# Two conditioned layers: NF4 LoRA feed-forward, then top-one mixture of experts

A Trainium2 kernel in raw Bass, and a series of changes to it. Each change is traced through the code, then its result is given.

The first half convolves the input, decodes 4-bit weights as sums of ramps with a low-rank term, runs the feed-forward layer and leaves its rows in `acc`. The second half mixes channels per batch, gates the 2048 rows to 8 experts, and lets the vector and tensor engines sort them into a `table` of `NS` = 23 tiles of 128 rows, `start` holding each expert's first tile. For each tile the gpsimd queue gathers rows into `zg` and `xg`, and the tensor engine transposes those in `zg` and multiplies them by the expert's weights in `KT` = 8 chunks. The sync queue keeps two experts in the halves of `wraw`; the scalar engine copies each chunk to `whr`, the vector engine subtracts the remainder into `wlr` (four slots each), and `three` multiplies the parts. Counting semaphores order all of it: `tiles_ready` for the tables, `whr_ready` and `wlr_ready` for conversion, `chunk_mm` for slots, and `wlr_ready` at `done`, a count loaded from `through`, for the reuse of a `wraw` half.

## The inputs

The reference program's inputs, by name, type and shape:

~~~text
x: float32 [32, 64, 1024]
cond_128: float32 [32, 128]
fside_S_0: float32 [64]
L0_cond_weight: float32 [64, 16, 9]
L0_cond_c_weight: float32 [64, 128]
L0_ffn_w_up_codes: int32 [2818048]
L0_ffn_w_up_absmax: float32 [44032]
L0_ffn_b_up: float32 [2752]
L0_ffn_w_up_lora_a: float32 [1024, 16]
L0_ffn_w_up_lora_b: float32 [16, 2752]
L0_ffn_w_down_codes: int32 [2818048]
L0_ffn_w_down_absmax: float32 [44032]
L0_ffn_b_down: float32 [1024]
L0_ffn_w_down_lora_a: float32 [2752, 16]
L0_ffn_w_down_lora_b: float32 [16, 1024]
L1_cond_W0: float32 [128, 128]
L1_cond_b0: float32 [128]
L1_cond_W1: float32 [128, 128]
L1_cond_b1: float32 [128]
L1_cond_W2: float32 [128, 8]
L1_cond_b2: float32 [8]
L1_cond_weight: float32 [8, 64, 64, 1]
L1_cond_bias_k: float32 [8, 64]
L1_ffn_gate_w: float32 [8, 1024]
L1_ffn_gate_b: float32 [8]
L1_ffn_expert_w: float32 [8, 1024, 1024]
L1_ffn_expert_b: float32 [8, 1024]
~~~

## The kernel

This version passes the check below. Parts that the changes do not touch are left out, as marked.

~~~python
from contextlib import ExitStack
import concourse.bass as bass
import numpy as np
from concourse import mybir
F32 = mybir.dt.float32
F32R = mybir.dt.float32r
I32 = mybir.dt.int32
U32 = mybir.dt.uint32
ALU = mybir.AluOpType
ACT = mybir.ActivationFunctionType
AX = mybir.AxisListType
P = 128
B, CH, L = 32, 64, 1024
GROUPS, TAPS = 4, 9
GC = CH // GROUPS
J = P // GC
MB = L // J + 1
N = B * CH
HID = 2752
NT = -(-HID // P)
UNITS = NT // 2
CHUNK = 512
NC = N // CHUNK
CB = CHUNK // CH
JOBS = NC * UNITS
WT = 4 * UNITS
KT = L // P
R = 16
RS = 32
RK = 3 * RS
E = 8
TILES = N // P
CT = TILES // NC
HB = B // 2
LATE = 24
GQ = 32
ST = P
TABLES = 8
NS = (N + E * (ST - 1)) // ST
NSP = NS + 1
SC = NS * ST // P
WIN = 4
ONEHOT = 5
EMPTY = 1 << 20
# ... lines 45 to 48 left out
def nf4_terms():
    f, terms = NF4.astype(np.float64), []
    for sign, near in ((1, 8), (-1, 7)):
        slope = base = 0.0
        side = []
        for n in range(4):
            c = near + 2 * sign * n
            new_slope = sign * (f[c + sign] - f[c])
            new_base = f[c] - new_slope * c
            side.append((sign, float(sign * (new_slope - slope)), float((base - new_base) / (new_slope - slope))))
            slope, base = new_slope, new_base
        terms += side[::-1]
    return terms
def wait(eng, sem, value):
    if isinstance(value, int) and value <= 0:
        return
    eng.wait_ge(sem, value)
def rounds(eng, n, last=False):
    yield 0
    with eng.Fori(1, n - last) as i:
        yield i
    if last:
        yield n - 1
def program(nc, x_nat, x_conv, toep, cond_t, ctx_w_t, chan_bias, codes_up, codes_dn, am_up, am_dn, bias_up,
            lora_tab, lora_up_b, lora_dn_at, w0, b0, w1, b1, w2, b2, kern, kern_b, gate_t, gate_b, gate_pick,
            exp_w, exp_b, out):
    TERMS = nf4_terms()
    NCH = len(TERMS) - 1
    ctx = ExitStack()
    with ctx:
        def sem(name):
            return ctx.enter_context(nc.semaphore(name))
        def sb(stack, name, shape, dt=F32):
            return stack.enter_context(nc.sbuf_tensor(name, shape, dt))
        bd_dram = nc.dram_tensor("batch_kernels", (B, CH, CH), F32, kind="Internal").ap()
        x1_dram = nc.dram_tensor("x1_parts", (NC, KT, P, 2 * CHUNK), F32, kind="Internal").ap()
        z_dram = nc.dram_tensor("z_rows", (N, L), F32, kind="Internal").ap()
        x_dram = nc.dram_tensor("x_rows", (N, L), F32, kind="Internal").ap()
# ... lines 87 to 196 left out
        loads = sb(moe, "loads", [P, 2, NSP], I32)
        through = sb(moe, "through", [P, E], I32)
        zidx = sb(moe, "zidx", [P, 2], I32)
        xidx = sb(moe, "xidx", [P, 4], I32)
        moe.close()
        pair = [ctx.enter_context(nc.psum_tensor(f"pair{i}", [P, 1024], F32)) for i in range(4)]
# ... lines 203 to 229 left out
        x_stored = [sem(f"x_stored{i}") for i in range(2)]
        iotas, route_const, route_dve, route_mm, row_ready, slot_mm, table_ready, tiles_ready = (sem(n) for n in (
            "iotas", "route_const", "route_dve", "route_mm", "row_ready", "slot_mm", "table_ready", "tiles_ready"))
        zidx_ready, xidx_ready = sem("zidx_ready"), sem("xidx_ready")
        zg_in = [sem(f"zg_in{i}") for i in range(2)]
        xg_in = [sem(f"xg_in{i}") for i in range(4)]
        xb_in = [sem(f"xb_in{i}") for i in range(4)]
        wraw_in = [[sem(f"wraw_in{b}{i}") for i in range(KT)] for b in range(2)]
        whr_ready, wlr_ready, chunk_mm = sem("whr_ready"), sem("wlr_ready"), sem("chunk_mm")
        tr_mm, zth_ready, ztl_ready, y_ready = sem("tr_mm"), sem("zth_ready"), sem("ztl_ready"), sem("y_ready")
        out_done = [sem(f"out_done{i}") for i in range(4)]
        act_passed, pool_passed, dve_passed = sem("act_passed"), sem("pool_passed"), sem("dve_passed")
        def whole(n):
            return wf[:, n // 4 % 2, n % 4]
        def high_part(n):
            return wh[:, 1 - n // 4 % 2, n % 4]
        def low_part(n):
            return wl[:, n // 4 % 2, n % 4]
        block = ctx.enter_context(nc.Block())
        MLP_CONSTS = 10
        @block.sync
        def _(sp):
# ... lines 252 to 254 left out
            def load_pair(p):
                wait(sp, conv_mm, 2 * p - 6)
                sp.dma_start(xcv[2 * p // LATE][p % 4][:], x_conv[:, 2 * p:2 * p + 2]).then_inc(xcv_in[p % 4], 16)
            def load_codes(i, n):
                wait(sp, term_ready, i * (8 * NCH) + NCH * (n - 1))
                src = codes_up if n % 4 < 2 else codes_dn
                sp.dma_start(codes[:, n % 2], src[bass.ds(i * 4 + 2 * (n // 4) + n % 2, 1)].rearrange(
                    "a p n -> p (a n)")).then_inc(codes_in[n % 2], 16)
            def load_lora(i, n):
                wait(sp, lora_ready, i * 8 + n)
                src = lora_up_b if n % 4 < 2 else lora_dn_at
                sp.dma_start(lora_raw[:], src[bass.ds(i * 4 + 2 * (n // 4) + n % 2, 1)].rearrange(
                    "a r n -> (a r) n")).then_inc(lora_in, 16)
            def load_scales(i, n):
                t = i * 4 + 2 * (n // 4) + n % 2
                wait(sp, scaled, i * 8 + n)
                if n % 4 < 2:
                    sp.dma_start(am[:, 0:P].rearrange("p (o n) -> p o n", o=1), am_up[bass.ds(t, 1)].rearrange(
                        "a k (o n) -> (a k) o n", o=1).broadcast_to([16, 8, P])).then_inc(am_in, 16)
                else:
                    sp.dma_start(am[:], am_dn[bass.ds(t, 1)].rearrange("a k (o n) -> (a k) o n", o=1)
                                 .broadcast_to([2, 64, L])).then_inc(am_in, 16)
# ... lines 277 to 316 left out
            for i in rounds(sp, UNITS // 2, last=True):
                for k in range(8):
                    if not isinstance(i, int) or i == 0 or k < 7:
                        load_codes(i, k + 5)
                    load_scales(i, k + 4)
                    if not isinstance(i, int) or i == 0 or k < 7:
                        load_lora(i, k + 5)
                    if not isinstance(i, int) or i > 0 or k + 2 >= NC:
                        load_x1(i, k + 2)
            load_x1(UNITS // 2, 2)
            load_x1(UNITS // 2, 3)
            for t in range(TILES):
                sp.wait_ge(acc_added, TILES * (UNITS - 1) + t + 1)
                sp.dma_start(x_dram[t * P:(t + 1) * P], acc[:, t]).then_inc(x_stored[t % 2], 16)
            sp.wait_ge(bdg_zero, 1)
            sp.dma_start(gts[:], gate_t).then_inc(gts_in, 16)
            for i in rounds(sp, TILES // 2):
                for k in range(2):
                    wait(sp, z_mm, i * 2 + k - 1)
                    for c in range(2):
                        sp.dma_start(bdg[c * CH:(c + 1) * CH, k, c * CH:(c + 1) * CH], bd_dram[bass.ds(
                            i * 4 + 2 * k + c, 1)].rearrange("a p n -> p (a n)")).then_inc(bdg_in[k], 16)
            def load_expert(e):
                for kt in range(KT):
                    if e > 1:
                        sp.wait_ge(wraw_in[e % 2][kt], 16 * (e // 2 + e % 2))
                    sp.dma_start(wraw[:, e % 2, kt], exp_w[e, :, kt]).then_inc(wraw_in[e % 2][kt], 16)
            for kt in range(KT):
                sp.sem_inc(wraw_in[1][kt], 16)
            load_expert(0)
            load_expert(1)
            sp.wait_ge(tiles_ready, TABLES)
            for e in range(2, E):
                done = sp.value_load(through[0:1, e - 1:e], min_val=1, max_val=NS * KT + 1)
                sp.wait_ge(wlr_ready, done)
                load_expert(e)
        @block.gpsimd
        def _(pool):
            last_row = pool.to_reg(N - 1)
            nc.gpsimd.memset(ident[:], 0.0).then_inc(ident_ready, 1)
            nc.gpsimd.memset(ones[:], 1.0).then_inc(ones_ready, 1)
            pool.wait_ge(ident_ready, 1)
            nc.gpsimd.affine_select(out=ident[:], in_=ident[:], compare_op=ALU.not_equal, fill=1.0, base=0,
                                    pattern=[[-1, P]], channel_multiplier=1).then_inc(ident_ready, 1)
            def store_x1(c):
                pool.wait_ge(x1l_ready, CB * (c + 1))
                for kt in range(KT):
                    pool.dma_start(x1_dram[c, kt], stages[c][:, kt].rearrange("p s t -> p (s t)").bitcast(F32)
                                   ).then_inc(x1_stored[c], 16)
            def load_rows(c):
                for t in range(CT * c, CT * (c + 1)):
                    pool.dma_start(acc[:, t], x_nat[t * P:(t + 1) * P]).then_inc(acc_in[c], 16)
            store_x1(0)
            store_x1(1)
            pool.wait_ge(agg_ready, 8)
            pool.dma_start(bd_dram.rearrange("b i o -> b (i o)"), aggs[:]).then_inc(aggs_stored, 16)
            store_x1(2)
            pool.wait_ge(up_mm, 2)
            pool.wait_ge(x1_stored[1], 16 * KT)
            load_rows(0)
            load_rows(1)
            store_x1(3)
            pool.wait_ge(up_mm, 3)
            pool.wait_ge(x1_stored[2], 16 * KT)
            load_rows(2)
            load_rows(3)
            pool.wait_ge(scaled, WT)
            pool.wait_ge(ab_mm, WT)
            nc.gpsimd.memset(bdg[:], 0.0).then_inc(bdg_zero, 1)
            pool.wait_ge(acc_added, TILES * UNITS)
            nc.gpsimd.iota(iota_i[:], [[1, P]], base=0, channel_multiplier=0).then_inc(iotas, 1)
            nc.gpsimd.iota(tokid[:], [[P, TILES]], base=1, channel_multiplier=1).then_inc(iotas, 1)
            nc.gpsimd.memset(tri[:], 1.0).then_inc(iotas, 1)
            nc.gpsimd.memset(oh[:, 0:WIN], 0.0).then_inc(iotas, 1)
            pool.wait_ge(iotas, 4)
            nc.gpsimd.affine_select(out=tri[:], in_=tri[:], compare_op=ALU.is_gt, fill=0.0, base=0,
                                    pattern=[[1, P]], channel_multiplier=-1).then_inc(iotas, 1)
            for i in rounds(pool, TILES // 2):
                for k in range(2):
                    wait(pool, z_ready, i * 2 + k + 1)
                    pool.dma_start(z_dram[bass.ds(i * 2 * P + k * P, P)], z32[:, k]).then_inc(z_stored[k], 16)
            pool.wait_ge(table_ready, 1)
            pool.wait_ge(tiles_ready, TABLES)
            for k in range(2):
                pool.wait_ge(z_stored[k], 16 * TILES // 2)
                pool.wait_ge(x_stored[k], 16 * TILES // 2)
            def gather_z(i, s):
                wait(pool, tr_mm, i * 4 + s - 1)
                pool.sem_inc(pool_passed, 1)
                nc.gpsimd.tensor_copy(zidx[:, s % 2:s % 2 + 1], table[:, bass.ds(i * 4 + s, 1)]).then_inc(zidx_ready, 1)
                wait(pool, zidx_ready, i * 4 + s + 1)
                pool.sem_inc(pool_passed, 1)
                pool.indirect_dma_start(zg[:, s % 2], None, z_dram, bass.IndirectOffsetOnAxis(zidx[:, s % 2:s % 2 + 1], 0),
                                        bounds_check=last_row, oob_is_err=False).then_inc(zg_in[s % 2], 16)
            def gather_x(i, s):
                wait(pool, out_done[s % 4], i * 16 + 16 * (s // 4))
                pool.sem_inc(pool_passed, 1)
                nc.gpsimd.tensor_copy(xidx[:, s % 4:s % 4 + 1], table[:, bass.ds(i * 4 + s, 1)]).then_inc(xidx_ready, 1)
                wait(pool, xidx_ready, i * 4 + s + 1)
                pool.sem_inc(pool_passed, 1)
                pool.indirect_dma_start(xg[:, s % 4], None, x_dram, bass.IndirectOffsetOnAxis(xidx[:, s % 4:s % 4 + 1], 0),
                                        bounds_check=last_row, oob_is_err=False).then_inc(xg_in[s % 4], 16)
            def add_bias(i, s):
                e = pool.value_load(eti[0:1, bass.ds(i * 4 + s, 1)], min_val=0, max_val=E - 1)
                wait(pool, xg_in[s % 4], i * 16 + 16 * (s // 4 + 1))
                pool.sem_inc(pool_passed, 1)
                pool.dma_start(xg[:, s % 4], exp_b[bass.ds(e, 1)].broadcast_to([P, L]), accum_op=ALU.add
                               ).then_inc(xb_in[s % 4], 16)
            def scatter(i, s):
                wait(pool, y_ready, i * 4 + s + 1)
                pool.sem_inc(pool_passed, 1)
                pool.indirect_dma_start(out, bass.IndirectOffsetOnAxis(xidx[:, s % 4:s % 4 + 1], 0), xg[:, s % 4], None,
                                        bounds_check=last_row, oob_is_err=False).then_inc(out_done[s % 4], 16)
            def tile(i, s):
                left = NS if not isinstance(i, int) else NS - 4 * i - s
                if left > 2:
                    gather_z(i, s + 2)
                    add_bias(i, s + 2)
                scatter(i, s)
                if left > 3:
                    gather_x(i, s + 3)
# ... lines 438 to 442 left out
            add_bias(0, 1)
            for i in rounds(pool, NS // 4):
                for s in range(4):
                    tile(i, s)
            for s in range(NS % 4):
                tile(NS // 4, s)
            for k in range(4):
                pool.wait_ge(out_done[k], 16 * len(range(k, NS, 4)))
        @block.scalar
        def _(act):
# ... lines 453 to 470 left out
            def aggregated(j):
                act.wait_ge(agg_mm, j + 1)
                nc.scalar.activation(aggs[:, j * 512:(j + 1) * 512], bank[j % 2][0:B], ACT.Copy).then_inc(agg_ready, 1)
            def look(out, n, m):
                sign, scale, bend = TERMS[m]
                return nc.scalar.activation(out, codes[:, n % 2], ACT.Relu, scale=scale, bias=-scale * bend)
            def head(i, n):
                act.wait_ge(codes_in[n % 2], i * 64 + 16 * (n // 2 + 1))
                unit = n // 4 - 2
                if isinstance(i, int) and i == 0 and n == 4:
                    act.wait_ge(conv_mm, B)
                if n % 4 < 2:
                    wait(act, up_mm, i * 8 + 4 * unit + 4)
                else:
                    wait(act, dn_mm, i * 32 + 4 * (4 * unit + 4))
                look(whole(n), n, 0).then_inc(head_ready, 1)
            def ramps(i, n, terms):
                for m in terms:
                    e = NCH * n + m - 1
                    wait(act, term_added, i * (8 * NCH) + e - 1)
                    look(term[:, e % 2], n, m).then_inc(term_ready, 1)
            def lora_high(i, n):
                act.wait_ge(lora_in, i * 128 + 16 * (n + 1))
                wait(act, ab_mm, i * 8 + n - 1)
                nc.scalar.activation(lora_t[:, n % 2], lora_raw[:], ACT.Copy).then_inc(lora_high_ready, 1)
            def high(i, n):
                act.wait_ge(w_ready, i * 8 + n + 1)
                nc.scalar.activation(high_part(n), whole(n), ACT.Copy).then_inc(wh_ready, 1)
            def relu(i, q):
                act.wait_ge(up_mm, i * 8 + q + 1)
                act.sem_inc(act_passed, 1)
                for s in range(2):
                    nc.scalar.activation(bank[s], bank[s], ACT.Relu,
# ... lines 504 to 508 left out
            def conv_high(k):
                c, col = k // CB, k % CB * CH
                act.wait_ge(conv_mm, k + 1)
                nc.scalar.activation(stages[c][:, :, 0, col:col + CH], bank[4 + k % 4].rearrange("p (j o) -> p j o", j=J),
                                     ACT.Copy).then_inc(x1h_ready, 1)
# ... lines 514 to 572 left out
            high(UNITS // 2, 3)
            for k in range(3):
                relu(UNITS // 2, k + 1)
            act.wait_ge(aggb_ready, 2)
            def z_bias(i, p):
                act.wait_ge(z_mm, i * 2 + p + 1)
                wait(act, z_stored[p % 2], i * 16 + 16 * (p // 2))
                wait(act, z_tr, i * 2 + p - 1)
                nc.scalar.activation(z32[:, p % 2], pair[2 * (p % 2)][:], ACT.Identity,
                                     bias=aggb[:, bass.ds(i * 2 + p, 1)]).then_inc(z_ready, 1)
            z_bias(0, 0)
            z_bias(0, 1)
            for i in rounds(act, TILES // 2 - 1):
                for k in range(2):
                    z_bias(i, k + 2)
            def z_high(i, s):
                act.wait_ge(tr_mm, i * 4 + s + 1)
                wait(act, chunk_mm, i * 32 + KT * (s - 1))
                nc.scalar.activation(zth[:, s % 2], pair[2 + s % 2][:].rearrange("p (k s) -> p k s", k=KT),
                                     ACT.Copy).then_inc(zth_ready, 1)
            def convert_high(i, s):
                load = [act.value_load(loads[0:1, b, bass.ds(i * 4 + s, 1)], min_val=16, max_val=8 * E + 16) for b in range(2)]
                buf = act.value_load(side[0:1, bass.ds(i * 4 + s, 1)], min_val=0, max_val=1)
                for kt in range(KT):
                    for b in range(2):
                        act.wait_ge(wraw_in[b][kt], load[b])
                    wait(act, chunk_mm, i * 32 + KT * s + kt - 3)
                    nc.scalar.activation(whr[:, kt % 4], wraw[:, bass.ds(buf, 1), kt].rearrange("p a n -> p (a n)"),
                                         ACT.Copy).then_inc(whr_ready, 1)
                    if kt == 5 and not (isinstance(i, int) and 4 * i + s == NS - 1):
                        z_high(i, s + 1)
            for k in range(2):
                act.wait_ge(x_stored[k], 16 * TILES // 2)
            act.wait_ge(tiles_ready, TABLES)
            z_high(0, 0)
            for i in rounds(act, NS // 4):
                for s in range(4):
                    convert_high(i, s)
            for s in range(NS % 4):
                convert_high(NS // 4, s)
        @block.vector
        def _(dve):
            def perceptron(step):
                if step == 0:
                    dve.wait_ge(mlp_mm, 3)
                    nc.vector.reduce_max(satt[:, 2 * E + 2:2 * E + 3], bank[1][0:B, 0:E], AX.X).then_inc(mlp_dve, 1)
                    dve.wait_ge(mlp_dve, 1)
                    nc.vector.tensor_scalar(satt[:, 2 * E:2 * E + 1], satt[:, 2 * E + 2:2 * E + 3], -1.0, None,
                                            ALU.mult).then_inc(mlp_dve, 1)
                elif step == 1:
                    dve.wait_ge(mlp_act, 3)
                    nc.vector.reciprocal(satt[:, 2 * E + 3:2 * E + 4], satt[:, 2 * E + 1:2 * E + 2]).then_inc(mlp_dve, 1)
                    dve.wait_ge(mlp_dve, 3)
                    nc.vector.tensor_scalar(satt[:, E:2 * E], satt[:, 0:E], satt[:, 2 * E + 3:2 * E + 4], None,
                                            ALU.mult).then_inc(mlp_dve, 1)
                elif step == 2:
                    dve.wait_ge(mlp_mm, 4)
                    nc.vector.tensor_copy(att_t[:], bank[0][0:E, 0:B]).then_inc(att_ready, 1)
                else:
                    dve.wait_ge(aggb_mm, 1)
                    for c in range(2):
                        rows = slice(64 * c, 64 * c + 64)
                        nc.vector.tensor_copy(aggb[rows, :], bank[1][rows, 0:B].rearrange(
                            "p (q c) -> p q c", c=2)[:, :, c]).then_inc(aggb_ready, 1)
            dve.wait_ge(ident_ready, 2)
            nc.vector.tensor_tensor(mask[:], ident[:, 0:B], ident[:, B:2 * B], ALU.add).then_inc(mask_ready, 1)
            dve.wait_ge(ctx_split, 1)
            nc.vector.tensor_tensor(ctxp[B:2 * B], bank[3][B:2 * B, 0:CH], ctxp[B:2 * B], ALU.subtract).then_inc(ctx_split, 1)
            dve.wait_ge(ctx_split, 2)
            dve.wait_ge(mask_ready, 1)
            def context(first, last):
                dst, at = (ctxd[0], first) if first < LATE else (ctxd[1], first - LATE)
                n = last - first
                nc.vector.tensor_tensor(dst[:, at:at + n], ctxp[:].rearrange("p (b o) -> p b o", b=1).broadcast_to([P, n, CH]),
                                        mask[:, first:last].rearrange("p (b o) -> p b o", o=1).broadcast_to([P, n, CH]),
                                        ALU.mult).then_inc(ctxd_ready, 1)
            context(0, CB)
            context(CB, LATE)
            def add_ramps(i, n, terms):
                for m in terms:
# ... lines 653 to 656 left out
                    else:
                        dve.wait_ge(term_added, i * (8 * NCH) + e)
                    op = ALU.add if TERMS[m][0] > 0 else ALU.subtract
                    nc.vector.tensor_tensor(whole(n), whole(n), term[:, e % 2], op).then_inc(term_added, 1)
            def scale(i, n):
                dve.wait_ge(am_in, i * 128 + 16 * (n + 1))
                dve.wait_ge(term_added, i * (8 * NCH) + NCH * (n + 1))
                if n % 4 < 2:
                    tile = whole(n).rearrange("p (k n) -> p k n", n=P)
                    by = am[:, 0:P].rearrange("p (o n) -> p o n", o=1).broadcast_to([P, KT, P])
                else:
                    tile, by = whole(n), am[:]
                nc.vector.tensor_tensor(tile, tile, by, ALU.mult).then_inc(scaled, 1)
            def add_lora(i, n):
                dve.wait_ge(ab_mm, i * 8 + n + 1)
                dve.wait_ge(scaled, i * 8 + n + 1)
                nc.vector.tensor_tensor(whole(n), whole(n), pair[1][:], ALU.add).then_inc(w_ready, 1)
            def lora_low(i, n):
                dve.wait_ge(lora_high_ready, i * 8 + n + 1)
                nc.vector.tensor_tensor(lora_t[2 * RS:RK, n % 2], lora_raw[2 * RS:RK], lora_t[2 * RS:RK, n % 2],
                                        ALU.subtract).then_inc(lora_ready, 1)
            def low(i, n):
                dve.wait_ge(wh_ready, i * 8 + n + 1)
                nc.vector.tensor_tensor(low_part(n), whole(n), high_part(n), ALU.subtract).then_inc(wl_ready, 1)
            def hidden_low(i, q):
                dve.wait_ge(hh_ready, i * 8 + q + 1)
                h = 2 * (q % 2)
                nc.vector.tensor_tensor(hl[:, h:h + 2], pair[0][:].rearrange("p (s t) -> p s t", s=2), hh[:, h:h + 2],
                                        ALU.subtract).then_inc(hl_ready, 1)
            def add_down(i, q, j):
                dve.wait_ge(dn_mm, i * 32 + 4 * q + j + 1)
                if isinstance(i, int) and i == 0 and q < NC:
                    dve.wait_ge(acc_in[q], 16 * CT)
                else:
                    dve.wait_ge(acc_added, i * 32 + 4 * (q - NC) + j + 1)
                a = acc[:, CT * (q % NC) + j]
                nc.vector.tensor_tensor(a, a, pair[2 + j % 2][:], ALU.add).then_inc(acc_added, 1)
            def conv_low(k):
                c, col = k // CB, k % CB * CH
                dve.wait_ge(x1h_ready, k + 1)
                nc.vector.tensor_tensor(stages[c][:, :, 1, col:col + CH], bank[4 + k % 4].rearrange("p (j o) -> p j o", j=J),
                                        stages[c][:, :, 0, col:col + CH], ALU.subtract).then_inc(x1l_ready, 1)
# ... lines 699 to 789 left out
            def by_tile(row):
                return row.rearrange("p (o e) -> p o e", o=1).broadcast_to([P, TILES, E])
            def by_entry(column, entries):
                return column.rearrange("p (t o) -> p t o", o=1).broadcast_to([P, column.shape[1], entries])
# ... lines 794 to 796 left out
            dve.wait_ge(route_const, 2)
            nc.vector.tensor_scalar(rising[:], iota_f[:, 0:E], -1.0, float(E), ALU.mult, ALU.add).then_inc(route_const, 1)
            nc.vector.tensor_scalar(room[:], iota_f[:, 0:TILES], float(ST), None, ALU.mult).then_inc(route_const, 1)
            nc.vector.tensor_tensor(before[:], by_entry(iota_f[:, 0:E], E),
                                    iota_f[:, 0:E].rearrange("p (o e) -> p o e", o=1).broadcast_to([P, E, E]),
                                    ALU.is_gt).then_inc(route_const, 1)
            dve.wait_ge(route_const, 5)
            def z_copied(i, k):
                dve.wait_ge(z_tr, i * 2 + k + 1)
                wait(dve, gate_mm, i * 2 + k)
                nc.vector.tensor_copy(zt[:], pair[1][:]).then_inc(zt_ready, 1)
            def logit(i, k):
                dve.wait_ge(gate_mm, i * 2 + k + 1)
                dve.sem_inc(dve_passed, 1)
                nc.vector.tensor_scalar(lt[:, bass.ds(i * 2 * P + k * P, P)], bank[6 + k][:, 0:P], gbs[:, 0:1], None,
                                        ALU.add).then_inc(lt_ready, 1)
            for i in rounds(dve, TILES // 2):
                for k in range(2):
# ... lines 815 to 817 left out
            def link(ins):
                step[0] += 1
                ins.then_inc(route_dve, 1)
                dve.wait_ge(route_dve, step[0])
# ... lines 822 to 826 left out
            link(nc.vector.tensor_tensor(own, logits[:], by_entry(peak[:], E), ALU.is_equal))
            link(nc.vector.tensor_tensor(own, own, by_tile(rising[:]), ALU.mult))
            link(nc.vector.reduce_max(peak[:], own, AX.X))
            link(nc.vector.tensor_tensor(own, own, by_entry(peak[:], E), ALU.is_equal))
            link(nc.vector.reduce_sum(ohs[:], own.rearrange("p t e -> p e t"), AX.X))
            dve.wait_ge(route_mm, 1)
            near = bank[1][:, 0:P].rearrange("p (t e) -> p t e", e=E)
            link(nc.vector.tensor_copy(run[:], near))
            link(nc.vector.tensor_tensor(place[:], bank[0][:, 0:P].rearrange("p (t e) -> p t e", e=E), run[:], ALU.add))
            for j in range(WIN, TILES, WIN):
                link(nc.vector.tensor_tensor(place[:, j:TILES], place[:, j:TILES], run[:, 0:TILES - j], ALU.add))
            dve.wait_ge(route_mm, 2)
            link(nc.vector.tensor_tensor(more[:], by_entry(bank[2][:, 0:E], TILES),
                                         room[:].rearrange("p (o e) -> p o e", o=1).broadcast_to([P, E, TILES]), ALU.is_gt))
            link(nc.vector.reduce_sum(ntl[:], more[:], AX.X))
            link(nc.vector.tensor_tensor(earlier[:], before[:], ntl[:].rearrange("p (o e) -> p o e", o=1).broadcast_to([P, E, E]),
                                         ALU.mult))
            link(nc.vector.reduce_sum(start[:], earlier[:], AX.X))
            link(nc.vector.scalar_tensor_tensor(out=place[:], in0=by_tile(start[:]), scalar=float(ST), in1=place[:],
                                                op0=ALU.mult, op1=ALU.add))
            link(nc.vector.tensor_tensor(place[:], place[:], own, ALU.mult))
            link(nc.vector.reduce_sum(slotf[:], place[:], AX.X))
            link(nc.vector.tensor_copy(sloti[:, 0], slotf[:]))
            nc.vector.tensor_single_scalar(sloti[:, 1], sloti[:, 0], P - 1, ALU.bitwise_and)
            link(nc.vector.tensor_single_scalar(sloti[:, 2], sloti[:, 0], P.bit_length() - 1, ALU.arith_shift_right))
            link(nc.vector.tensor_copy(slotp[:], sloti[:, 1:3]))
            link(nc.vector.tensor_tensor(atcol[:], by_entry(slotp[:, 1], SC),
                                         iota_f[:, 0:SC].rearrange("p (o c) -> p o c", o=1).broadcast_to([P, TILES, SC]),
                                         ALU.is_equal))
            link(nc.vector.tensor_tensor(atcol[:], atcol[:], by_entry(token[:], SC), ALU.mult))
            for t in range(0, TILES, CT):
                nc.vector.tensor_tensor(atrow[:, t:t + CT], by_entry(slotp[:, 0, t:t + CT], P),
                                        iota_f[:].rearrange("p (o r) -> p o r", o=1).broadcast_to([P, CT, P]),
                                        ALU.is_equal).then_inc(row_ready, 1)
            link(nc.vector.tensor_tensor(past[:, :, 0:E - 1],
                                         start[:, 1:E].rearrange("p (o e) -> p o e", o=1).broadcast_to([P, NSP, E - 1]),
                                         by_entry(iota_f[:, 0:NSP], E - 1), ALU.is_le))
            link(nc.vector.reduce_sum(etf[:], past[:, :, 0:E - 1], AX.X))
            nc.vector.tensor_scalar(through[:], start[:], float(KT), 1.0, ALU.mult, ALU.add).then_inc(tiles_ready, 1)
            nc.vector.tensor_copy(eti[:], etf[:]).then_inc(tiles_ready, 1)
            dve.wait_ge(tiles_ready, 2)
            nc.vector.tensor_single_scalar(side[:], eti[:], 1, ALU.bitwise_and).then_inc(tiles_ready, 1)
            dve.wait_ge(tiles_ready, 3)
            nc.vector.tensor_copy(sidef[:], side[:]).then_inc(tiles_ready, 1)
            dve.wait_ge(tiles_ready, 4)
            nc.vector.tensor_tensor(loaded[:, 0], etf[:], sidef[:], ALU.subtract).then_inc(tiles_ready, 1)
            nc.vector.tensor_tensor(loaded[:, 1], etf[:], sidef[:], ALU.add).then_inc(tiles_ready, 1)
            dve.wait_ge(tiles_ready, 6)
            for b in range(2):
                nc.vector.tensor_scalar(loads[:, b], loaded[:, b], 8.0, 16.0, ALU.mult, ALU.add).then_inc(tiles_ready, 1)
            dve.wait_ge(slot_mm, 1)
            link(nc.vector.tensor_scalar(empty[:], bank[3][:, 0:SC], 0.0, float(EMPTY), ALU.is_equal, ALU.mult))
            nc.vector.scalar_tensor_tensor(out=table[:], in0=bank[3][:, 0:SC], scalar=-1.0, in1=empty[:], op0=ALU.add,
                                           op1=ALU.add).then_inc(table_ready, 1)
            def z_low(i, s):
                dve.wait_ge(zth_ready, i * 4 + s + 1)
                nc.vector.tensor_tensor(ztl[:, s % 2], pair[2 + s % 2][:].rearrange("p (k s) -> p k s", k=KT), zth[:, s % 2],
                                        ALU.subtract).then_inc(ztl_ready, 1)
            def add_rows(i, s):
                wait(dve, chunk_mm, i * 32 + KT * (s + 1))
                dve.wait_ge(xb_in[s % 4], i * 16 + 16 * (s // 4 + 1))
                nc.vector.tensor_tensor(xg[:, s % 4], xg[:, s % 4], pair[s % 2][:], ALU.add).then_inc(y_ready, 1)
            def convert_low(i, s):
                buf = dve.value_load(side[0:1, bass.ds(i * 4 + s, 1)], min_val=0, max_val=1)
                for kt in range(KT):
                    dve.wait_ge(whr_ready, i * 32 + KT * s + kt + 1)
                    nc.vector.tensor_tensor(wlr[:, kt % 4], wraw[:, bass.ds(buf, 1), kt].rearrange("p a n -> p (a n)"),
                                            whr[:, kt % 4], ALU.subtract).then_inc(wlr_ready, 1)
                    if kt == 1 and not (isinstance(i, int) and i == s == 0):
                        add_rows(*before_it(i, s))
                    if kt == 5 and not (isinstance(i, int) and 4 * i + s == NS - 1):
                        z_low(i, s + 1)
            def before_it(i, s):
                return (i, s - 1) if s else (i - 1, 3)
            dve.sem_inc(wlr_ready, 1)
            dve.wait_ge(tiles_ready, TABLES)
            z_low(0, 0)
            for i in rounds(dve, NS // 4):
                for s in range(4):
                    convert_low(i, s)
            for s in range(NS % 4):
                convert_low(NS // 4, s)
            add_rows(NS // 4, NS % 4 - 1)
        @block.tensor
        def _(pe):
            mm = nc.tensor.matmul
            def three(ps, ah, al, bh, bl, first, last):
                mm(ps, ah, bh, start=first, stop=False)
                mm(ps, ah, bl, start=False, stop=False)
                return mm(ps, al, bh, start=False, stop=last)
            pe.wait_ge(ident_ready, 2)
            pe.wait_ge(ones_ready, 1)
            pe.wait_ge(ctx_const, 48)
            mm(bank[3][:, 0:CH], ct[:], cwt[:], start=True, stop=False)
            mm(bank[3][:, 0:CH], ones[0:1, :], cbias[:], start=False, stop=True).then_inc(ctx_mm, 1)
            def perceptron(step):
                if step == 0:
                    pe.wait_ge(mlp_const, 16 * MLP_CONSTS)
                    mm(bank[0][:, 0:B], w0s[:], ct[:, 0:B], start=True, stop=True).then_inc(mlp_mm, 1)
                elif step == 1:
                    pe.wait_ge(mlp_act, 1)
                    mm(bank[1][:, 0:B], w1s[:], hid1[:], start=True, stop=True).then_inc(mlp_mm, 1)
                elif step == 2:
                    pe.wait_ge(mlp_act, 2)
                    mm(bank[1][0:B, 0:E], hid2[:], w2s[:], start=True, stop=False)
                    mm(bank[1][0:B, 0:E], ones[0:1, 0:B], b2s[:], start=False, stop=True).then_inc(mlp_mm, 1)
                elif step == 3:
                    pe.wait_ge(mlp_dve, 4)
# ... lines 935 to 938 left out
            def aggregate(j):
                if j == 0:
                    pe.wait_ge(aggb_ready, 2)
                wait(pe, agg_ready, j - 1)
                mm(bank[j % 2][0:B], att_t[:], kerns[:, j * 512:(j + 1) * 512], start=True, stop=True).then_inc(agg_mm, 1)
# ... lines 944 to 1040 left out
            def z_product(i, p):
                pe.wait_ge(bdg_in[p % 2], i * 32 + 32 * (p // 2 + 1))
                wait(pe, z_ready, i * 2 + p - 1)
                for h in range(2):
                    rows = acc[:, bass.ds(i * 2 + p, 1), h * 512:(h + 1) * 512].rearrange("p a l -> p (a l)")
                    ins = mm(bank[4 * (p % 2) + h], bdg[:, p % 2], rows, start=True, stop=True)
                ins.then_inc(z_mm, 1)
            def z_transposed(i, p):
                pe.wait_ge(z_ready, i * 2 + p + 1)
                wait(pe, zt_ready, i * 2 + p)
                for kt in range(KT):
                    ins = nc.tensor.transpose(pair[1][:, kt * P:(kt + 1) * P], z32[:, p % 2, kt * P:(kt + 1) * P], ident[:])
                ins.then_inc(z_tr, 1)
            def gate(i, p):
                pe.wait_ge(zt_ready, i * 2 + p + 1)
                wait(pe, lt_ready, i * 2 + p - 1)
                for kt in range(KT):
                    ins = mm(bank[6 + p][kt % 4 * GQ:(kt % 4 + 1) * GQ, 0:P], gts[:, kt], zt[:, kt * P:(kt + 1) * P],
                             start=kt < 4, stop=kt >= 4)
                ins.then_inc(gate_mm, 1)
# ... lines 1061 to 1066 left out
                    z_transposed(i, k)
                    if not isinstance(i, int) or i == 0:
                        z_product(i, k + 2)
                    gate(i, k)
            pe.wait_ge(lt_ready, TILES)
            for t in range(TILES):
                ins = mm(bank[6][:, t * E:(t + 1) * E], lt[:, t * P:(t + 1) * P], pick[:], start=True, stop=True)
            ins.then_inc(logit_tr, 1)
            pe.wait_ge(route_dve, ONEHOT)
            pe.wait_ge(iotas, 5)
            mm(bank[0][:, 0:P], tri[:], oh[:, WIN:WIN + TILES].rearrange("p t e -> p (t e)"), start=True, stop=True)
            for j in range(1, WIN + 1):
                ins = mm(bank[1][:, 0:P], ones[:], oh[:, WIN - j:WIN - j + TILES].rearrange("p t e -> p (t e)"),
                         start=j == 1, stop=j == WIN)
            ins.then_inc(route_mm, 1)
            pe.wait_ge(route_dve, ONEHOT + 1)
            mm(bank[2][:, 0:E], ones[:], ohs[:], start=True, stop=True).then_inc(route_mm, 1)
            for t in range(TILES):
                if t % CT == 0:
                    pe.wait_ge(row_ready, t // CT + 1)
                ins = mm(bank[3][:, 0:SC], atrow[:, t], atcol[:, t], start=t == 0, stop=t == TILES - 1)
            ins.then_inc(slot_mm, 1)
            pe.wait_ge(table_ready, 1)
            def rows_transposed(i, s):
                pe.wait_ge(zg_in[s % 2], i * 32 + 16 * (s // 2 + 1))
                wait(pe, ztl_ready, i * 4 + s - 1)
                for kt in range(KT):
                    ins = nc.tensor.transpose(pair[2 + s % 2][:, kt * P:(kt + 1) * P], zg[:, s % 2, kt * P:(kt + 1) * P], ident[:])
                ins.then_inc(tr_mm, 1)
            def product(i, s):
                pe.wait_ge(ztl_ready, i * 4 + s + 1)
                wait(pe, y_ready, i * 4 + s - 1)
                for kt in range(KT):
                    pe.wait_ge(wlr_ready, i * 32 + KT * s + kt + 2)
                    for h in range(2):
                        d = slice(h * 512, (h + 1) * 512)
                        ins = three(bank[2 * (s % 2) + h], zth[:, s % 2, kt], ztl[:, s % 2, kt], whr[:, kt % 4, d],
                                    wlr[:, kt % 4, d], kt == 0, kt == KT - 1)
                    ins.then_inc(chunk_mm, 1)
                    if kt == 3 and not (isinstance(i, int) and 4 * i + s == NS - 1):
                        rows_transposed(i, s + 1)
            rows_transposed(0, 0)
            for i in rounds(pe, NS // 4):
                for s in range(4):
                    product(i, s)
            for s in range(NS % 4):
                product(NS // 4, s)
def layouts(x, cond_128, fside_S_0, L0_cond_weight, L0_cond_c_weight, L0_ffn_w_up_codes, L0_ffn_w_up_absmax,
            L0_ffn_b_up, L0_ffn_w_up_lora_a, L0_ffn_w_up_lora_b, L0_ffn_w_down_codes, L0_ffn_w_down_absmax, L0_ffn_b_down,
            L0_ffn_w_down_lora_a, L0_ffn_w_down_lora_b, L1_cond_W0, L1_cond_b0, L1_cond_W1, L1_cond_b1, L1_cond_W2,
            L1_cond_b2, L1_cond_weight, L1_cond_bias_k, L1_ffn_gate_w, L1_ffn_gate_b, L1_ffn_expert_w, L1_ffn_expert_b):
    def padded(a, axis, size):
        room = [(0, 0)] * a.ndim
        room[axis] = (0, size - a.shape[axis])
        return np.pad(a, room)
    half = TAPS // 2
    xp = np.pad(x, ((0, 0), (0, 0), (half, J * MB - L - half)))
    x_conv = xp.reshape(B, GROUPS, GC, MB, J).transpose(2, 4, 0, 1, 3).reshape(P, B, GROUPS, MB)
    w = L0_cond_weight.reshape(GROUPS, GC, GC, TAPS)
    toep = np.zeros((GC, J, 2, GROUPS, J, GC), w.dtype)
    for d in range(2):
        for jp in range(J):
            for j in range(J):
                tap = J * d + jp - j
                if 0 <= tap < TAPS:
                    toep[:, jp, d, :, j, :] = w[:, :, :, tap].transpose(2, 0, 1)
    cu = padded(L0_ffn_w_up_codes.reshape(HID, P, J), 0, NT * P).reshape(NT, P, P, J).transpose(0, 2, 3, 1)
# ... lines 1134 to 1144 left out
    return dict(
        x_nat=x.reshape(N, L), x_conv=x_conv, toep=toep.reshape(P, 2, GROUPS, P), cond_t=np.tile(cond_128.T, (1, P // B)),
# ... lines 1147 to 1154 left out
        gate_b=padded(L1_ffn_gate_b, 0, P).reshape(P, 1), gate_pick=np.tile(np.eye(GQ, E, dtype=np.float32), (P // GQ, 1)),
        exp_w=L1_ffn_expert_w.transpose(0, 2, 1).reshape(E, KT, P, L).transpose(0, 2, 1, 3), exp_b=L1_ffn_expert_b)
def kernel(**inputs):
# ... lines 1158 to 1161 left out
    args = {name: nc.dram_tensor(name, a.shape, mybir.dt.from_np(a.dtype), kind="ExternalInput").ap()
            for name, a in arrays.items()}
    out = nc.dram_tensor("out", (N, L), F32, kind="ExternalOutput").ap()
# ... lines 1165 to 1168 left out
~~~

## The check

Each version is built for the chip and then run in the instruction-level simulator with its race detector on. The run must end, and the outputs must be finite and agree with the reference within bounds. A version can fail by a data race (a PSUM bank conflict among them), a semaphore race, a deadlock, NaN or inf, wrong values, a read of memory that it has not written, or a refusal by the build. The simulator fills memory that was never written with NaN and refuses most reads of bytes that still belong to an earlier tile.

## Change 1, to the kernel above

~~~diff
--- before.py
+++ after.py
@@ -347,7 +347,7 @@
             load_expert(1)
             sp.wait_ge(tiles_ready, TABLES)
             for e in range(2, E):
-                done = sp.value_load(through[0:1, e - 1:e], min_val=1, max_val=NS * KT + 1)
+                done = sp.value_load(through[0:1, e - 1:e], min_val=1, max_val=NS * KT)
                 sp.wait_ge(wlr_ready, done)
                 load_expert(e)
         @block.gpsimd
@@ -603,7 +603,7 @@
                         z_high(i, s + 1)
             for k in range(2):
                 act.wait_ge(x_stored[k], 16 * TILES // 2)
-            act.wait_ge(tiles_ready, TABLES)
+            act.wait_ge(tiles_ready, 4)
             z_high(0, 0)
             for i in rounds(act, NS // 4):
                 for s in range(4):
@@ -862,7 +862,7 @@
                                          start[:, 1:E].rearrange("p (o e) -> p o e", o=1).broadcast_to([P, NSP, E - 1]),
                                          by_entry(iota_f[:, 0:NSP], E - 1), ALU.is_le))
             link(nc.vector.reduce_sum(etf[:], past[:, :, 0:E - 1], AX.X))
-            nc.vector.tensor_scalar(through[:], start[:], float(KT), 1.0, ALU.mult, ALU.add).then_inc(tiles_ready, 1)
+            nc.vector.tensor_scalar(through[:], start[:], float(KT), 1.0, ALU.mult, ALU.max).then_inc(tiles_ready, 1)
             nc.vector.tensor_copy(eti[:], etf[:]).then_inc(tiles_ready, 1)
             dve.wait_ge(tiles_ready, 2)
             nc.vector.tensor_single_scalar(side[:], eti[:], 1, ALU.bitwise_and).then_inc(tiles_ready, 1)
@@ -898,7 +898,6 @@
                         z_low(i, s + 1)
             def before_it(i, s):
                 return (i, s - 1) if s else (i - 1, 3)
-            dve.sem_inc(wlr_ready, 1)
             dve.wait_ge(tiles_ready, TABLES)
             z_low(0, 0)
             for i in rounds(dve, NS // 4):
@@ -1097,7 +1096,7 @@
                 pe.wait_ge(ztl_ready, i * 4 + s + 1)
                 wait(pe, y_ready, i * 4 + s - 1)
                 for kt in range(KT):
-                    pe.wait_ge(wlr_ready, i * 32 + KT * s + kt + 2)
+                    pe.wait_ge(wlr_ready, i * 32 + KT * s + kt + 1)
                     for h in range(2):
                         d = slice(h * 512, (h + 1) * 512)
                         ins = three(bank[2 * (s % 2) + h], zth[:, s % 2, kt], ztl[:, s % 2, kt], whr[:, kt % 4, d],
~~~

The change removes the extra increment of `wlr_ready`, lowers by one the count for which `product` waits, builds `through` with a floor of 1 in place of an added 1, and lets the scalar engine start at `tiles_ready` 4. Two things are to be checked: whether `loads` is written before `convert_high` reads it, and whether `done` covers every read of the `wraw` half that `load_expert` overwrites.

`tiles_ready` gets eight increments, the last two from `loads`. The scalar engine passes its own wait at 4, but `z_high(0, 0)` then stands at `act.wait_ge(tr_mm, i * 4 + s + 1)`, a count of 1. `rows_transposed(0, 0)` posts it once `zg_in[0]` is 16, and only `gather_z` raises that, on a queue already past `pool.wait_ge(tiles_ready, TABLES)`, which is 8. `convert_high` comes after `z_high(0, 0)`, so `loads` and `side` are written before it reads them.

Expert `e` overwrites the half of expert `e - 2`, whose tiles all lie before `start[e - 1]`. `wlr_ready` now counts converted chunks alone, and `done` is 8 times that `start`, at most 184, so each of those chunks has been subtracted. Every subtraction waited for `whr_ready`, which covers the scalar read too. At a `start` of 0 nothing needs cover; the floor asks for chunk 0, which experts 0 and 1, loaded ahead of any `done`, supply when either has a token. `product` asks for c + 1 at chunk c, 184 at the last, and 23 × 8 = 184 arrive.

Verdict: it passes the check.

Result: the version passed the check.

## Change 2, to the kernel above

~~~diff
--- before.py
+++ after.py
@@ -898,7 +898,6 @@
                         z_low(i, s + 1)
             def before_it(i, s):
                 return (i, s - 1) if s else (i - 1, 3)
-            dve.sem_inc(wlr_ready, 1)
             dve.wait_ge(tiles_ready, TABLES)
             z_low(0, 0)
             for i in rounds(dve, NS // 4):
@@ -1097,7 +1096,7 @@
                 pe.wait_ge(ztl_ready, i * 4 + s + 1)
                 wait(pe, y_ready, i * 4 + s - 1)
                 for kt in range(KT):
-                    pe.wait_ge(wlr_ready, i * 32 + KT * s + kt + 2)
+                    pe.wait_ge(wlr_ready, i * 32 + KT * s + kt + 1)
                     for h in range(2):
                         d = slice(h * 512, (h + 1) * 512)
                         ins = three(bank[2 * (s % 2) + h], zth[:, s % 2, kt], ztl[:, s % 2, kt], whr[:, kt % 4, d],
~~~

The change removes the vector engine's initial increment of `wlr_ready` and lowers by one the count for which `product` waits, while `through` keeps its added 1. Two things are to be checked: whether `convert_low` for each chunk that `product` reads is counted in `wlr_ready` before that read, and whether the chunk that `done` now counts last can be converted before the `load_expert` call which waits for it.

`wlr_ready` now starts at 0 and rises by 1 with each `convert_low` subtraction. `product` waits for `i * 32 + KT * s + kt + 1`, which for chunk c is c + 1, so the chunk it reads is itself counted. The last chunk asks for 160 + 16 + 7 + 1 = 184, and 23 tiles of 8 chunks supply 184. Each subtraction first waited for `whr_ready`, so the matching `whr` slot is written too.

`done` is 8 times `start[e - 1]` plus 1. The first 8 × `start[e - 1]` chunks include every read of the half that expert `e - 2` used, so the cover has one chunk to spare. The spare one is the first chunk of tile `start[e - 1]`, which belongs to expert `e - 1` given that the gate sends at least one of the 2048 tokens to each of experts 1 to 6. Its weights lie in the other half, from the preceding `load_expert` call, and `loads` for that tile asks for no expert beyond `e - 1`. Its `chunk_mm` wait concerns earlier chunks only. It is converted without `load_expert(e)`, so no circle closes.

Verdict: it passes the check.

Result: the version passed the check.

## Change 3, on top of change 1

~~~diff
--- before.py
+++ after.py
@@ -603,7 +603,7 @@
                         z_high(i, s + 1)
             for k in range(2):
                 act.wait_ge(x_stored[k], 16 * TILES // 2)
-            act.wait_ge(tiles_ready, 4)
+            act.wait_ge(tiles_ready, TABLES)
             z_high(0, 0)
             for i in rounds(act, NS // 4):
                 for s in range(4):
~~~

The change raises the scalar engine's wait on `tiles_ready` ahead of `z_high(0, 0)` from 4 to `TABLES`. Two things are to be checked: whether `loads` and `side` are both complete when `convert_high` reads them with `value_load`, and whether a `done` taken from `through`, now a product with a floor of 1, covers the last read of the `wraw` half that `load_expert` overwrites.

`side` posts the third increment of `tiles_ready` and `loads` the seventh and eighth, with vector waits at 2, 3, 4 and 6 between the steps; `TABLES` is 8. At `act.wait_ge(tiles_ready, TABLES)` all eight writes have finished, and `convert_high` comes later on the scalar queue. The scalar lines after this wait raise only `zth_ready` and `whr_ready`, for which none of the eight table steps waits, so the higher count holds nothing up. Both tables are complete when `value_load` reads them.

`load_expert(e)` overwrites the half of expert `e - 2`, whose tiles all lie before `start[e - 1]`. In the version it starts from, `wlr_ready` begins at 0, so a count of 8 times `start[e - 1]` means that `convert_low` has subtracted every chunk of those tiles. Each subtraction waited for `whr_ready`, so the scalar read of the chunk is over as well. At a `start` of 0 there is no earlier read to cover; the floor of 1 asks for chunk 0, which experts 0 and 1, loaded ahead of any `done`, supply when either has a token.

Verdict: it passes the check.

Result: the version passed the check.

## Change 4, to the kernel above

~~~diff
--- before.py
+++ after.py
@@ -862,7 +862,7 @@
                                          start[:, 1:E].rearrange("p (o e) -> p o e", o=1).broadcast_to([P, NSP, E - 1]),
                                          by_entry(iota_f[:, 0:NSP], E - 1), ALU.is_le))
             link(nc.vector.reduce_sum(etf[:], past[:, :, 0:E - 1], AX.X))
-            nc.vector.tensor_scalar(through[:], start[:], float(KT), 1.0, ALU.mult, ALU.add).then_inc(tiles_ready, 1)
+            nc.vector.tensor_scalar(through[:], start[:], float(KT), 1.0, ALU.mult, ALU.max).then_inc(tiles_ready, 1)
             nc.vector.tensor_copy(eti[:], etf[:]).then_inc(tiles_ready, 1)
             dve.wait_ge(tiles_ready, 2)
             nc.vector.tensor_single_scalar(side[:], eti[:], 1, ALU.bitwise_and).then_inc(tiles_ready, 1)
~~~

The change computes `through` as the larger of `start` times `KT` and 1, where it was that product plus 1, and leaves the counting of `wlr_ready` as it was. Two things are to be checked: whether a `start` of zero gives a `done` within its declared bounds, and whether `done` covers `convert_low`'s read of the last `wraw` chunk that `load_expert` overwrites.

`start` counts whole tiles, from 0 to 23, so `through` now lies between 1 and 184. A `start` of 0 gives 1, inside `min_val=1` and `max_val=NS * KT + 1`, which is 185. `dve.sem_inc(wlr_ready, 1)` has already supplied that 1, and with no earlier tile there is no read to protect, so this place holds.

Now take `e` = 2 with tiles on expert 0. `load_expert(2)` overwrites half 0, which the first 8 × `start[1]` chunks read, and `done` is exactly 8 × `start[1]`. One count of `wlr_ready` came from the initial increment, so the wait is met after 8 × `start[1]` - 1 subtractions. The missing one is `kt` 7 of expert 0's last tile, which reads `wraw` half 0, chunk 7.

The sync queue then issues its eight loads. The one for `kt` 7 waits further only for `wraw_in[0][7]` at 16, which reports that the old weights arrived and says nothing of their use. Chunks 0 to 6 are covered, but the write into chunk 7 is unordered with `convert_low`'s read and with the scalar copy before it: a data race on `wraw`.

Verdict: it fails with a data race.

Result: the version failed with a data race.

~~~text
RaceCondition: Single-core race (core 0)
WRITE(wraw) without proper synchronization with prior op READ(wraw) which is DVE instruction #897, but this WRITE is only synchronized with DVE instructions through #896. The current op is SDMA packets on HWDGE queue of SP (qSPDynamicHW) engines 0,1,2,3,4,5,6,7,8,9,10,11,12,13,14,15 (#545 on engine 0).
Prior Instruction I-5948 : DVE TensorTensor out=[dt.float32r@wlr_set+3072:[[4096, 128], [1, 1024]]] in=[dt.float32@wraw_set:R[DVE_tmp_5953][[16384, 128], [1, 1024]], dt.float32r@whr_set+3072:[[4096, 128], [1, 1024]]] op=AluOpType.subtract  update:S[wlr_ready]++1
[cut]
~~~

## Change 5, to the kernel above

~~~diff
--- before.py
+++ after.py
@@ -396,7 +396,7 @@
                     wait(pool, z_ready, i * 2 + k + 1)
                     pool.dma_start(z_dram[bass.ds(i * 2 * P + k * P, P)], z32[:, k]).then_inc(z_stored[k], 16)
             pool.wait_ge(table_ready, 1)
-            pool.wait_ge(tiles_ready, TABLES)
+            pool.wait_ge(tiles_ready, 4)
             for k in range(2):
                 pool.wait_ge(z_stored[k], 16 * TILES // 2)
                 pool.wait_ge(x_stored[k], 16 * TILES // 2)
~~~

The change lowers the gpsimd engine's wait on `tiles_ready`, ahead of its gathers, from `TABLES` to 4. Two things are to be checked: whether `eti` and `table` are complete when `add_bias`, `gather_z` and `gather_x` read them, and whether the buffers that this queue fills after the wait, such as `zg` and `xg`, hold no bytes that the vector engine's remaining table steps still use.

`eti` posts the second increment of `tiles_ready`, and the vector engine waits for 2, 3 and 4 before its next steps, so a count of 4 means that `through`, `eti`, `side` and `sidef` are all written. `add_bias` reads only `eti` of these. `gather_z` and `gather_x` read `table`, and the line above the changed one, `pool.wait_ge(table_ready, 1)`, is met by the very instruction that writes `table`. Both inputs are complete.

The vector steps beyond count 4 are the two for `loaded`, the two for `loads`, then `empty` and `table`. The instruction that raises `table_ready` is the last of them on an in-order queue. `dve.wait_ge(tiles_ready, 6)` covers `loaded`; after `loads` comes `empty`, for which `link` waits. When the gpsimd queue passes `table_ready`, the `loaded` and `loads` steps have done their reads and writes, so filling `zg` and `xg` meets no table step still at work. The sync and scalar engines read `through`, `loads` and `side` behind their own waits for `TABLES`, which are untouched.

Verdict: it passes the check.

Result: the version passed the check.
